# A change to a kernel

A Trainium2 kernel in Tile for eight cores. Each change is traced through the code before it is run; then its result is given, and at the end why.

## The inputs

From the reference program:

~~~python
kernel_name = 'mk_cond_resid_d2_seqx_r2_08221c'
~~~

The reference program's inputs, by name, type and shape, before any split over the cores:

~~~text
x: bfloat16 [4, 1024, 1024]
cond_2048: bfloat16 [4, 1024]
L0_cond_W_emb: bfloat16 [1024, 2048]
L0_cond_b_emb: bfloat16 [2048]
L0_cond_g_norm: bfloat16 [1024]
L0_cond_W_qkv: bfloat16 [1024, 3072]
L0_cond_g_q: bfloat16 [64]
L0_cond_g_k: bfloat16 [64]
L0_cond_W_out: bfloat16 [1024, 1024]
L1_cond_b: bfloat16 [1024]
~~~

## The kernel

This version passes the check below.

~~~python
import concourse.bass as bass
import concourse.tile as tile
from concourse import mybir
from concourse.libnrt import PhysicalAddress, get_dma_mask_from_physical, logical_to_physical_core_id
from concourse.masks import make_identity
BF = mybir.dt.bfloat16
F32 = mybir.dt.float32
A = mybir.AluOpType
AF = mybir.ActivationFunctionType
POOL = mybir.EngineType.Pool
SP = mybir.EngineType.SP
ALL = ("core_a", "core_b", "hbm")
PAIR = ("core_a", "core_b")
def input_shard_spec():
    return {
        "x": (PAIR, None, None),
        "L0_cond_W_emb": (None, ALL),
        "L0_cond_W_out": (None, "hbm"),
        "L1_cond_b": ("hbm",),
    }
def _target(arm, r):
    base = arm.logical - arm.logical % 8
    phys = logical_to_physical_core_id(base + r, arm.node_id_4)
    pa = PhysicalAddress.from_phys(phys, node_id=arm.node_id_4)
    return pa, get_dma_mask_from_physical(arm.pa.phys, phys)
def kernel(tc, ins, outs):
    nc = tc.nc
    x, cond = ins["x"], ins["cond_2048"]
    We, be = ins["L0_cond_W_emb"], ins["L0_cond_b_emb"]
    gn, Wqkv = ins["L0_cond_g_norm"], ins["L0_cond_W_qkv"]
    gq, gk = ins["L0_cond_g_q"], ins["L0_cond_g_k"]
    Wo, b1 = ins["L0_cond_W_out"], ins["L1_cond_b"]
    out = outs[0]
    pieces = [(0, 2), (256, 2), (512, 2), (768, 1), (896, 1)]
    gath = [nc.dram_tensor(f"gath{i}", [8, 128, n, 512], BF, kind="Internal") for i, (_, n) in enumerate(pieces)]
    qb = [(0, 256), (256, 256), (512, 256), (768, 128), (896, 128)]
    sq_blk = [(0, 512), (512, 256), (768, 128), (896, 128)]
    trips = [(0, 0, 4), (1, 0, 4), (2, 0, 4), (3, 0, 4), (4, 0, 3), (4, 3, 4)]
    pid = nc.partition_id()
    half = pid & 1
    ENG = mybir.EngineType
    with (
        tc.sbuf_pool(name="sb", bufs=1) as sb,
        tc.sbuf_pool(name="wk", bufs=2) as wk,
        tc.sbuf_pool(name="pt", bufs=3) as pt,
        tc.psum_pool(name="psS", bufs=2) as psS,
        tc.psum_pool(name="psA", bufs=4) as psA,
        tc.manual_schedule(engines={ENG.PE, ENG.Activation, ENG.DVE, ENG.Pool, ENG.SP}),
    ):
        ident = sb.tile([128, 128], BF, name="ident")
        rows = [sb.tile([128, 128], BF, name=f"rows{i}") for i in range(2)]
        We_s = sb.tile([128, 8, 256], BF, name="We_s")
        xt = [sb.tile([128, 1024], BF, name=f"xt{i}") for i in range(8)]
        W_s = [[sb.tile([128, 8, 256], BF, name=f"W{i}{j}") for j in range(2)] for i in range(2)]
        Wv = sb.tile([128, 8, 512], BF, name="Wv")
        Wo_s = [sb.tile([128, 4, 512], BF, name=f"Wo{i}") for i in range(2)]
        b1_s = sb.tile([128, 512], BF, name="b1_s")
        oT = [sb.tile([128, 4, n], BF, name=f"oT{i}") for i, (_, n) in enumerate(qb)]
        peer = [sb.tile([128, p1 - p0, qb[b][1]], BF, name=f"peer{i}") for i, (b, p0, p1) in enumerate(trips)]
        ssr = sb.tile([128, 8, 2], F32, name="ssr")
        ost = [sb.tile([128, n, 512], BF, name=f"ost{i}") for i, (_, n) in enumerate(pieces)]
        for t in rows:
            nc.vector.memset(t[:], 0.0)
        nc.scalar.dma_start(out=rows[0][0:32, :], in_=cond[:, :].rearrange("b (k c) -> (b k) c", c=128))
        nc.scalar.preload_act_table_set("natural_log_exp_and_others")
        nc.sync.dma_start(out=We_s[:], in_=We[:, :].rearrange("(k p) c -> p k c", p=128))
        nc.scalar.dma_start(out=rows[1][0:16, :], in_=be[:].rearrange("(r c) -> r c", c=128))
        nc.scalar.dma_start(out=rows[1][16:24, :], in_=gn[:].rearrange("(r c) -> r c", c=128))
        for w, g in enumerate((gq, gk)):
            nc.scalar.dma_start(
                out=rows[1][24 + w : 25 + w, :].rearrange("a (d c) -> a d c", d=2),
                in_=g[:].rearrange("(a d c) -> a d c", a=1, d=1).broadcast_to([1, 2, 64]),
            )
        xr = x[0, :, :].rearrange("(n p) d -> p n d", p=128)
        Wr = Wqkv[:, :].rearrange("(k p) c -> p k c", p=128)
        for i in range(4):
            nc.sync.dma_start(out=xt[i][:], in_=xr[:, i, :])
        for w in (1, 0):
            nc.sync.dma_start(out=W_s[w][0][:], in_=Wr[:, :, bass.ds(half * 512 + 1024 * w, 256)])
        for i in range(4, 8):
            nc.sync.dma_start(out=xt[i][:], in_=xr[:, i, :])
        nc.sync.dma_start(out=Wv[:], in_=Wr[:, :, bass.ds(half * 512 + 2048, 512)])
        for w in range(2):
            nc.sync.dma_start(out=W_s[w][1][:], in_=Wr[:, :, bass.ds(half * 512 + 1024 * w + 256, 256)])
        nc.sync.dma_start(
            out=Wo_s[0][:], in_=Wo[bass.ds(half * 512, 512), :].rearrange("(k p) c -> p k c", p=128)
        )
        nc.sync.dma_start(
            out=Wo_s[1][:], in_=Wo[bass.ds(512 - half * 512, 512), :].rearrange("(k p) c -> p k c", p=128)
        )
        nc.sync.dma_start(out=b1_s[:], in_=b1[:].rearrange("(a c) -> a c", a=1).broadcast_to([128, 512]))
        make_identity(nc, ident[:])
        e6 = sb.tile([128, 1], F32, name="e6")
        nc.vector.memset(e6[:], 1e-6)
        with tc.collective(
            replica_groups=[list(range(8))],
            shared_outs=[ssr[:], *[t[:] for t in peer], *[t[:, :, :, :] for t in gath]],
            sems=12,
        ) as cc:
            cps = psA.tile([128, 128], BF, name="cps", tag="acc")
            nc.tensor.transpose(cps[:], rows[0][:], ident[:])
            condT = sb.tile([128, 8, 4], BF, name="condT")
            nc.vector.tensor_copy(condT[:], cps[:, 0:32].rearrange("p (b k) -> p k b", b=4))
            eps = psA.tile([128, 2, 4], F32, name="eps", tag="acc")
            for c in range(2):
                for k in range(8):
                    nc.tensor.matmul(
                        eps[:, c, :],
                        We_s[:, k, 128 * c : 128 * c + 128],
                        condT[:, k, :],
                        start=(k == 0),
                        stop=(k == 7),
                    )
            ssm = sb.tile([128, 2, 4, 2], F32, name="ssm")
            nc.vector.tensor_copy(ssm[:], eps[:].unsqueeze(3).broadcast_to([128, 2, 4, 2]))
            inc = cc.remote_dma_broadcast_einops(
                ssr[:],
                ssm[:].rearrange("p c b d -> p c (b d)"),
                remote_sem=cc.sems[0],
                rearrange="R p c S -> S p R c",
            )
            cc.wait_inc(cc.sems[0], inc, acquire=[ssr[:]])
            vps = psA.tile([128, 128], BF, name="vps", tag="acc")
            nc.tensor.transpose(vps[:], rows[1][:], ident[:])
            vec = sb.tile([128, 26], F32, name="vec")
            ssx = sb.tile([128, 8], F32, name="ssx")
            rx = sb.tile([128, 8], F32, name="rx")
            xnT = sb.tile([128, 8, 1024], BF, name="xnT")
            dg = {}
            KO = (4, 5, 6, 7, 0, 1, 2, 3)
            def x_stats(i):
                scr = wk.tile([128, 1024], BF, name="scr", tag=f"scr{i % 2}", bufs=1)
                if i % 2 == 0:
                    nc.scalar.activation(scr[:], xt[i][:], AF.Square, accum_out=ssx[:, i : i + 1])
                else:
                    nc.vector.scalar_tensor_tensor(
                        scr[:], xt[i][:], 1.0, xt[i][:], A.mult, A.mult, accum_out=ssx[:, i : i + 1]
                    )
            def x_rms(i):
                sl = slice(i, i + 1)
                nc.scalar.activation(rx[:, sl], ssx[:, sl], AF.Ln, scale=1.0 / 1024, bias=e6[:])
                nc.scalar.activation(rx[:, sl], rx[:, sl], AF.Exp, scale=-0.5)
                dg[i] = wk.tile([128, 128], BF, name=f"dg{i}", tag="dg", bufs=8)
                if i % 4 in (1, 2):
                    nc.scalar.activation(dg[i][:], ident[:], AF.Identity, scale=rx[:, sl])
                else:
                    nc.vector.tensor_scalar(dg[i][:], ident[:], rx[:, sl], None, A.mult)
            def x_tr(ps, i, db):
                c = 128 * (i % 4)
                nc.tensor.matmul(
                    ps[:, c : c + 128], xt[i][:, 128 * db : 128 * db + 128], dg[i][:], start=True, stop=True
                )
            def x_mod(ps, th, db):
                dst = xnT[:, db, 512 * th : 512 * th + 512]
                if db % 2 == 0:
                    nc.vector.tensor_scalar(
                        dst, ps, s1[:, db : db + 1], ssb[:, 8 + db : 9 + db], A.mult, A.add
                    )
                else:
                    nc.scalar.activation(
                        dst, ps, AF.Identity, scale=s1[:, db : db + 1], bias=ssb[:, 8 + db : 9 + db]
                    )
            def x_banks(n):
                big = [psS.tile([128, 2, 512], F32, name="psxx", tag="S") for _ in range(2)]
                return [big[i // 2][:, i % 2, :] for i in range(4)] + [
                    psA.tile([128, 512], F32, name="psx", tag="acc")[:] for _ in range(n)
                ]
            x_stats(0)
            x_stats(1)
            nc.vector.tensor_copy(vec[:], vps[:, 0:26])
            x_rms(0)
            x_stats(2)
            x_stats(3)
            for i in range(1, 4):
                x_rms(i)
            ssb = sb.tile([128, 16], F32, name="ssb")
            nc.vector.tensor_tensor(ssb[:], ssr[:].rearrange("p r c -> p (r c)"), vec[:, 0:16], A.add)
            s1 = sb.tile([128, 8], F32, name="s1")
            nc.vector.scalar_tensor_tensor(s1[:], ssb[:, 0:8], 1.0, vec[:, 16:24], A.add, A.mult)
            psx = x_banks(4)
            for i in range(4):
                for db in KO:
                    x_tr(psx[db], i, db)
            for db in KO:
                x_mod(psx[db], 0, db)
            msk = sb.tile([128, 4], BF, name="msk")
            gg = sb.tile([128, 1], F32, name="gg")
            g8 = sb.tile([128, 1], F32, name="g8")
            nc.gpsimd.tensor_tensor(gg[:], vec[:, 24:25], vec[:, 25:26], A.mult)
            nc.gpsimd.tensor_scalar(g8[:], gg[:], 0.125, None, A.mult)
            nc.gpsimd.tensor_tensor(gg[:], gg[:], gg[:], A.mult)
            nc.gpsimd.memset(msk[:], 0.0)
            for hh in range(2):
                sl = slice(64 * hh, 64 * hh + 64)
                nc.gpsimd.memset(msk[sl, hh : hh + 1], 1.0)
                nc.gpsimd.tensor_copy(msk[sl, 2 + hh : 3 + hh], gg[sl, :])
            V = sb.tile([128, 8, 8, 65], BF, name="V")
            nc.gpsimd.memset(V[:, :, :, 64:65], 1.0)
            xpT = sb.tile([128, 4, 1027], BF, name="xpT")
            nc.gpsimd.memset(xpT[:, :, 0:3], 0.0)
            dgc = sb.tile([128, 4, 4, 128], BF, name="dgc")
            wc = sb.tile([128, 4, 4], F32, name="wc")
            def late_consts(m):
                if m == 0:
                    nc.gpsimd.tensor_copy(wc[:], condT[:, bass.ds((nc.gpsimd.partition_id() & 1) * 4, 4), :])
                    nc.gpsimd.tensor_scalar(wc[:, :, 3:4], wc[:, :, 3:4], 1.0, None, A.add)
                for j in range(4):
                    nc.gpsimd.tensor_scalar(dgc[:, m, j, :], ident[:], wc[:, m, j : j + 1], None, A.mult)
                blk = Wo_s[0][:, m, 128 * m : 128 * m + 128]
                nc.gpsimd.tensor_tensor(blk, blk, ident[:], A.add)
            qT = [sb.tile([128, 1024], BF, name=f"qT{p}") for p in range(4)]
            kT = [sb.tile([128, 1024], BF, name=f"kT{p}") for p in range(4)]
            rq = sb.tile([128, 2, 4, 4, 2], BF, name="rq")
            G = sb.tile([128, 2, 4, 4, 2], F32, name="G")
            raw, sq, rb = {}, {}, {}
            def U(p, w, th, late=False):
                ps = psA.tile([128, 512], F32, name="psq", tag="acc")
                for i, k in enumerate(KO):
                    nc.tensor.matmul(
                        ps[:],
                        W_s[w][p // 2][:, k, 128 * (p % 2) : 128 * (p % 2) + 128],
                        xnT[:, k, 512 * th : 512 * th + 512],
                        start=(i == 0),
                        stop=(i == 7),
                    )
                def evac():
                    sq[p, w, th] = wk.tile([128, 512], BF, name="sq", tag="sq", bufs=5)
                    raw[p, w, th] = wk.tile([128, 512], BF, name="raw", tag="raw", bufs=6)
                    nc.scalar.activation(sq[p, w, th][:], ps[:], AF.Square)
                    nc.vector.tensor_copy(raw[p, w, th][:], ps[:])
                if late:
                    return evac
                evac()
            def N1(p, w, th):
                n = 2 if w else 4
                ssq = psA.tile([128, 4, n], F32, name="ssq", tag="acc")
                for i in range(4):
                    nc.tensor.matmul(
                        ssq[:, i, :], sq[p, w, th][:, 128 * i : 128 * i + 128], msk[:, 0:n], start=True, stop=True
                    )
                ln = wk.tile([128, 4, 2], F32, name="ln", tag="ln")
                nc.scalar.activation(ln[:], ssq[:, :, 0:2], AF.Ln, scale=1.0 / 64, bias=e6[:])
                if w:
                    r = wk.tile([128, 4, 2], BF, name="r", tag="r")[:]
                else:
                    r = rq[:, th, p, :, :]
                nc.scalar.activation(r, ln[:], AF.Exp, scale=-0.5)
                if not w:
                    nc.vector.tensor_copy(G[:, th, p, :, :], ssq[:, :, 2:4])
                rb[p, w, th] = wk.tile([128, 4, 2, 64], BF, name="rb", tag="rb", bufs=4)
                nc.gpsimd.tensor_copy(rb[p, w, th][:], r.unsqueeze(3).broadcast_to([128, 4, 2, 64]))
            def N2(p, w, th):
                R = psA.tile([128, 512], F32, name="R", tag="acc")
                for i in range(4):
                    nc.tensor.matmul(
                        R[:, 128 * i : 128 * i + 128], rb[p, w, th][:, i, :, :], ident[:], start=True, stop=True
                    )
                sl = slice(512 * th, 512 * th + 512)
                if w:
                    nc.vector.tensor_tensor(kT[p][:, sl], raw[p, w, th][:], R[:], A.mult)
                else:
                    nc.vector.scalar_tensor_tensor(qT[p][:, sl], raw[p, w, th][:], g8[:], R[:], A.mult, A.mult)
            def VU(t):
                ps = psA.tile([128, 512], F32, name="psv", tag="acc")
                for k in range(8):
                    nc.tensor.matmul(
                        ps[:],
                        xnT[:, k, 128 * t : 128 * t + 128],
                        Wv[:, k, :],
                        start=(k == 0),
                        stop=(k == 7),
                    )
                nc.vector.tensor_copy(V[:, t, :, 0:64], ps[:].rearrange("p (h d) -> p h d", h=8))
            PT = {}
            def S(p, s, kts):
                q0, n = sq_blk[s]
                if (p, s) not in PT:
                    g = {512: 1, 256: 2, 128: 4}[n]
                    t = pt.tile([128, g, 8, 2, n], BF, name="PT", tag="PT")
                    for a in range(g):
                        PT[p + a, s] = t[:, a]
                g = 512 // n
                for k0 in kts[::g]:
                    ps = psS.tile([128, 2, g, n], F32, name="S", tag="S")
                    for j in range(g):
                        for hh in range(2):
                            sl = slice(64 * hh, 64 * hh + 64)
                            nc.tensor.matmul(
                                ps[:, hh, j, :],
                                kT[p][sl, 128 * (k0 + j) : 128 * (k0 + j) + 128],
                                qT[p][sl, q0 : q0 + n],
                                start=True,
                                stop=True,
                            )
                    nc.scalar.activation(
                        PT[p, s][:, k0 : k0 + g, :, :].rearrange("p j h q -> p h j q"), ps[:], AF.Exp
                    )
            def SH(p, b):
                S(p, 0, (2 * b, 2 * b + 1))
            def SQ(p, s, b):
                S(p, s, tuple(range(4 * b, 4 * b + 4)))
            o_t = {}
            def PV(p, b):
                q0, n = qb[b]
                s = max(i for i, (r, _) in enumerate(sq_blk) if r <= q0)
                c0, n = q0 - sq_blk[s][0], n // 128
                o = o_t[p, b] = wk.tile([128, 2, 128], BF, name="o", tag="o", bufs=4)
                for hh in range(2):
                    ps = psA.tile([128, 2, 65], F32, name="pso", tag="acc")
                    for a in range(n):
                        for kt in range(8):
                            nc.tensor.matmul(
                                ps[:, a, :],
                                PT[p, s][:, kt, hh, c0 + 128 * a : c0 + 128 * a + 128],
                                V[:, kt, 2 * p + hh, :],
                                start=(kt == 0),
                                stop=(kt == 7),
                            )
                    rc = wk.tile([128, 2, 1], F32, name="rc", tag="rc")
                    nc.vector.reciprocal(rc[:, 0:n, :], ps[:, 0:n, 64:65])
                    nc.vector.tensor_tensor(
                        o[:, 0:n, 64 * hh : 64 * hh + 64],
                        ps[:, 0:n, 0:64],
                        rc[:, 0:n, :].broadcast_to([128, n, 64]),
                        A.mult,
                    )
            def OT(p, b):
                n = qb[b][1]
                tp = psA.tile([128, 256], BF, name="tp", tag="acc")
                for a in range(n // 128):
                    nc.tensor.transpose(tp[:, 128 * a : 128 * a + 128], o_t[p, b][:, a, :], ident[:])
                nc.vector.tensor_copy(oT[b][:, p, :], tp[:, 0:n])
            def send_o(i):
                b, p0, p1 = trips[i]
                for arm in tc.SwitchCoreId([POOL], n=128):
                    pa, mask = _target(arm, (arm.logical % 8) ^ 1)
                    cc.remote_dma(
                        peer[i][:],
                        oT[b][:, p0:p1, :],
                        remote_sem=cc.sems[1 + i],
                        pid=pa.pnc,
                        routing_id=pa.rid,
                        dma_engine_mask=mask,
                    )
                    cc.wait_inc(cc.sems[1 + i], bin(mask).count("1"), acquire=[peer[i][:]])
            ops = {}
            pe_half = nc.tensor.partition_id() & 1
            def OPa(b, m, np=4):
                t0, n = qb[b]
                ps = ops[b, m] = psA.tile([128, 512], F32, name="psu", tag="acc")
                ms = slice(128 * m, 128 * m + 128)
                for p in range(np):
                    nc.tensor.matmul(ps[:, 0:n], Wo_s[0][:, p, ms], oT[b][:, p, :], start=(p == 0), stop=False)
                for i in range(n // 128):
                    nc.tensor.matmul(
                        ps[:, 128 * i : 128 * i + 128],
                        xt[t0 // 128 + i][:, bass.ds(pe_half * 512 + 128 * m, 128)],
                        ident[:],
                        start=False,
                        stop=False,
                    )
            def OPb(i, m):
                b, p0, p1 = trips[i]
                t0, n = qb[b]
                ps = ops[b, m]
                ms = slice(128 * m, 128 * m + 128)
                for p in range(p0, p1):
                    nc.tensor.matmul(ps[:, 0:n], Wo_s[1][:, p, ms], peer[i][:, p - p0, :], start=False, stop=(p == 3))
                if p1 == 4:
                    nc.vector.tensor_copy(xpT[:, m, 3 + t0 : 3 + t0 + n], ps[:, 0:n])
            def OPc(b, m):
                n = qb[b][1]
                nc.tensor.matmul(
                    ops[b, m][:, 0:n], Wo_s[0][:, 3, 128 * m : 128 * m + 128], oT[b][:, 3, :], start=False, stop=False
                )
            def OP(b, m):
                OPa(b, m)
                OPb(b, m)
            def CV(t):
                for pc, (r0, n) in enumerate(pieces):
                    if r0 <= 128 * t < r0 + 128 * n:
                        break
                i = t - r0 // 128
                ps = psA.tile([128, 512], F32, name="psc", tag="acc")
                t0 = 128 * t
                for m in range(4):
                    for j in range(4):
                        nc.tensor.matmul(
                            ps[:, 128 * m : 128 * m + 128],
                            xpT[:, m, t0 + j : t0 + j + 128],
                            dgc[:, m, j, :],
                            start=(j == 0),
                            stop=(j == 3),
                        )
                nc.vector.tensor_tensor(ost[pc][:, i, :], ps[:], b1_s[:], A.add)
            cva = {}
            def CVV(pc):
                t0 = pieces[pc][0]
                y = cva[pc] = wk.tile([128, 4, 256], BF, name="cvy", tag="cvy", bufs=1)
                acc = wk.tile([128, 2, 256], F32, name="cvacc", tag="cvacc", bufs=1)
                for m in range(4):
                    tap = lambda j: xpT[:, m, t0 + j : t0 + j + 256]
                    a0 = acc[:, m % 2, :]
                    nc.vector.tensor_scalar(a0, tap(0), wc[:, m, 0:1], None, A.mult)
                    for j in range(1, 4):
                        nc.vector.scalar_tensor_tensor(
                            y[:, m, :] if j == 3 else a0, tap(j), wc[:, m, j : j + 1], a0, A.mult, A.add
                        )
            def CVT(pc):
                for i in range(2):
                    ps = psA.tile([128, 512], BF, name="psc", tag="acc")
                    for m in range(4):
                        nc.tensor.transpose(
                            ps[:, 128 * m : 128 * m + 128], cva[pc][:, m, 128 * i : 128 * i + 128], ident[:]
                        )
                    nc.vector.tensor_tensor(ost[pc][:, i, :], ps[:], b1_s[:], A.add)
            def send_out(pc):
                r0, n = pieces[pc]
                orows = out[:, r0 : r0 + 128 * n, :].rearrange("b (i p) (h c) -> b h p i c", p=128, h=2)
                sem = cc.sems[7 + pc]
                for arm in tc.SwitchCoreId([POOL, SP], n=128):
                    r = arm.logical % 8
                    if r:
                        pa, mask = _target(arm, 0)
                        cc.remote_dma(
                            gath[pc][r, :, :, :],
                            ost[pc][:],
                            remote_sem=sem,
                            pid=pa.pnc,
                            routing_id=pa.rid,
                            dma_engine_mask=mask,
                        )
                    else:
                        tot = sum(
                            bin(get_dma_mask_from_physical(_target(arm, k)[0].phys, arm.pa.phys)).count("1")
                            for k in range(1, 8)
                        )
                        nc.sync.dma_start(out=orows[0, 0], in_=ost[pc][:])
                        cc.wait_inc(sem, tot, acquire=[gath[pc][:, :, :, :]])
                        nc.sync.dma_start(out=orows[0, 1], in_=gath[pc][1, :, :, :])
                        for bb in range(1, 4):
                            if n == 1:
                                nc.sync.dma_start(
                                    out=out[bb, r0 : r0 + 128, :].rearrange("p (h c) -> p h c", h=2),
                                    in_=gath[pc][2 * bb : 2 * bb + 2, :, 0, :].rearrange("h p c -> p h c"),
                                )
                            else:
                                for h in range(2):
                                    nc.sync.dma_start(out=orows[bb, h], in_=gath[pc][2 * bb + h, :, :, :])
            e1 = U(0, 1, 0, True)
            e2 = U(0, 0, 0, True)
            e3 = U(1, 1, 0, True)
            for i in range(4, 8):
                x_stats(i)
            x_rms(4)
            x_rms(5)
            x_rms(6)
            x_rms(7)
            e1()
            psx = x_banks(0)
            for db in range(4):
                for i in range(4, 8):
                    x_tr(psx[db], i, db)
            e2()
            e3()
            N1(0, 1, 0)
            N1(0, 0, 0)
            for db in range(4):
                x_mod(psx[db], 1, db)
            def x_late(db):
                ps = psA.tile([128, 512], F32, name="psx", tag="acc")
                for i in range(4, 8):
                    x_tr(ps, i, db)
                x_mod(ps[:], 1, db)
            U(1, 0, 0)
            x_late(4); x_late(5)
            N2(0, 1, 0)
            VU(0)
            N2(0, 0, 0)
            x_late(6); x_late(7)
            VU(1)
            SH(0, 0); U(0, 1, 1); N1(1, 1, 0); N1(1, 0, 0)
            SH(0, 1); U(1, 1, 1); N1(0, 1, 1); N2(1, 1, 0)
            VU(2); N2(0, 1, 1); N2(1, 0, 0)
            SH(0, 2); VU(3); N1(1, 1, 1)
            SH(0, 3); VU(4); U(2, 1, 0); N2(1, 1, 1)
            SH(1, 0); VU(5); N1(2, 1, 0)
            SH(1, 1); U(2, 0, 0); VU(6); N2(2, 1, 0)
            SH(1, 2); U(2, 1, 1); VU(7); N1(2, 0, 0)
            SH(1, 3); N1(2, 1, 1); PV(0, 0); N2(2, 0, 0)
            late_consts(0)
            SH(2, 0); PV(0, 1); U(3, 1, 0); N2(2, 1, 1)
            SH(2, 1); U(3, 0, 0); N1(3, 1, 0); OT(0, 0)
            SH(2, 2); U(3, 1, 1); N1(3, 0, 0); N2(3, 1, 0); OT(0, 1)
            late_consts(1)
            SH(2, 3); PV(1, 0); N1(3, 1, 1); N2(3, 0, 0)
            SH(3, 0); PV(1, 1); N2(3, 1, 1); OT(1, 0)
            late_consts(2)
            SH(3, 1); U(0, 0, 1); OT(1, 1)
            SH(3, 2); U(1, 0, 1); N1(0, 0, 1)
            late_consts(3)
            SH(3, 3); PV(2, 0); U(2, 0, 1); N1(1, 0, 1); N2(0, 0, 1)
            SQ(0, 1, 0); U(3, 0, 1); N1(2, 0, 1); OT(2, 0); N2(1, 0, 1)
            SQ(0, 1, 1); PV(2, 1); PV(3, 0); N1(3, 0, 1); N2(2, 0, 1); OT(2, 1); OT(3, 0)
            send_o(0)
            SQ(1, 1, 0); PV(3, 1); N2(3, 0, 1)
            SQ(1, 1, 1); OP(0, 0); OT(3, 1)
            send_o(1)
            SQ(2, 1, 0); OP(0, 1); PV(0, 2)
            SQ(2, 1, 1); OP(0, 2); OP(0, 3)
            CVV(0)
            SQ(3, 1, 0); OP(1, 0); OT(0, 2); PV(1, 2); OP(1, 1)
            SQ(3, 1, 1); OP(1, 2); OT(1, 2); OP(1, 3)
            CVT(0)
            send_out(0)
            CVV(1)
            SQ(0, 2, 0); PV(2, 2)
            SQ(0, 2, 1)
            SQ(1, 2, 0); OT(2, 2); PV(3, 2)
            SQ(1, 2, 1); CVT(1); OT(3, 2)
            send_o(2)
            send_out(1)
            SQ(2, 2, 0); PV(0, 3)
            SQ(2, 2, 1); OP(2, 0)
            SQ(3, 2, 0); PV(1, 3); OP(2, 1)
            SQ(3, 2, 1); OT(0, 3); OP(2, 2)
            SQ(0, 3, 0); PV(2, 3); OP(2, 3); OT(1, 3)
            CVV(2)
            SQ(0, 3, 1); PV(3, 3); OT(2, 3)
            SQ(1, 3, 0); OT(3, 3)
            send_o(3)
            SQ(1, 3, 1); PV(0, 4)
            SQ(2, 3, 0); CVT(2)
            send_out(2)
            SQ(2, 3, 1); PV(1, 4); OT(0, 4)
            SQ(3, 3, 0); OP(3, 0); OP(3, 1); OT(1, 4)
            SQ(3, 3, 1); PV(2, 4); OP(3, 2); OP(3, 3); OT(2, 4)
            send_o(4)
            OPa(4, 0, 3)
            PV(3, 4)
            CV(6)
            OT(3, 4)
            send_o(5)
            send_out(3)
            for m in range(1, 4):
                OPa(4, m, 3)
            for m in range(4):
                OPc(4, m)
                OPb(4, m)
            for m in range(4):
                OPb(5, m)
            CV(7)
            send_out(4)
~~~

## The check

Each version is built for the chip and then run in the instruction-level simulator with its race detector on. The run must end, and the outputs must be finite and agree with the reference within bounds. A version can fail by a data race, a semaphore race, a deadlock, NaN or inf, wrong values, a read of memory that it has not written, or a refusal by the build. The simulator fills memory that was never written with NaN and refuses most reads of bytes that still belong to an earlier tile. Tile gives a tile its slot at its first write; tiles of one tag take their slots in the order in which the code first writes them, while other ready work may be reordered; a deadlock over slots is found when the kernel is built.

## Change 1, to the kernel above

~~~diff
--- before.py
+++ after.py
@@ -49,7 +49,7 @@
     ):
         ident = sb.tile([128, 128], BF, name="ident")
         rows = [sb.tile([128, 128], BF, name=f"rows{i}") for i in range(2)]
-        We_s = sb.tile([128, 8, 256], BF, name="We_s")
+        We_s = wk.tile([128, 8, 256], BF, name="We_s", tag="We", bufs=1)
         xt = [sb.tile([128, 1024], BF, name=f"xt{i}") for i in range(8)]
         W_s = [[sb.tile([128, 8, 256], BF, name=f"W{i}{j}") for j in range(2)] for i in range(2)]
         Wv = sb.tile([128, 8, 512], BF, name="Wv")
@@ -58,7 +58,7 @@
         oT = [sb.tile([128, 4, n], BF, name=f"oT{i}") for i, (_, n) in enumerate(qb)]
         peer = [sb.tile([128, p1 - p0, qb[b][1]], BF, name=f"peer{i}") for i, (b, p0, p1) in enumerate(trips)]
         ssr = sb.tile([128, 8, 2], F32, name="ssr")
-        ost = [sb.tile([128, n, 512], BF, name=f"ost{i}") for i, (_, n) in enumerate(pieces)]
+        ost = [None, None] + [sb.tile([128, n, 512], BF, name=f"ost{i + 2}") for i, (_, n) in enumerate(pieces[2:])]
         for t in rows:
             nc.vector.memset(t[:], 0.0)
         nc.scalar.dma_start(out=rows[0][0:32, :], in_=cond[:, :].rearrange("b (k c) -> (b k) c", c=128))
@@ -394,18 +394,20 @@
                         )
                 nc.vector.tensor_tensor(ost[pc][:, i, :], ps[:], b1_s[:], A.add)
             cva = {}
-            def CVV(pc):
+            ost01 = wk.tile([128, 2, 2, 512], BF, name="ost01", tag="We", bufs=1)
+            ost[0:2] = ost01[:, 0], ost01[:, 1]
+            def CVV(pc, m):
                 t0 = pieces[pc][0]
-                y = cva[pc] = wk.tile([128, 4, 256], BF, name="cvy", tag="cvy", bufs=1)
-                acc = wk.tile([128, 2, 256], F32, name="cvacc", tag="cvacc", bufs=1)
-                for m in range(4):
-                    tap = lambda j: xpT[:, m, t0 + j : t0 + j + 256]
-                    a0 = acc[:, m % 2, :]
-                    nc.vector.tensor_scalar(a0, tap(0), wc[:, m, 0:1], None, A.mult)
-                    for j in range(1, 4):
-                        nc.vector.scalar_tensor_tensor(
-                            y[:, m, :] if j == 3 else a0, tap(j), wc[:, m, j : j + 1], a0, A.mult, A.add
-                        )
+                if m == 0:
+                    cva[pc] = wk.tile([128, 4, 256], BF, name="cvy", tag=f"scr{pc % 2}", bufs=1)
+                acc = wk.tile([128, 256], F32, name="cvacc", tag="cvacc", bufs=2)
+                for j in range(4):
+                    src = xpT[:, m, t0 + j : t0 + j + 256]
+                    if j == 0:
+                        nc.vector.tensor_scalar(acc[:], src, wc[:, m, 0:1], None, A.mult)
+                    else:
+                        dst = cva[pc][:, m, :] if j == 3 else acc[:]
+                        nc.vector.scalar_tensor_tensor(dst, src, wc[:, m, j : j + 1], acc[:], A.mult, A.add)
             def CVT(pc):
                 for i in range(2):
                     ps = psA.tile([128, 512], BF, name="psc", tag="acc")
@@ -414,6 +416,9 @@
                             ps[:, 128 * m : 128 * m + 128], cva[pc][:, m, 128 * i : 128 * i + 128], ident[:]
                         )
                     nc.vector.tensor_tensor(ost[pc][:, i, :], ps[:], b1_s[:], A.add)
+            def OV(b, m):
+                OP(b, m)
+                CVV(b, m)
             def send_out(pc):
                 r0, n = pieces[pc]
                 orows = out[:, r0 : r0 + 128 * n, :].rearrange("b (i p) (h c) -> b h p i c", p=128, h=2)
@@ -501,48 +506,45 @@
             late_consts(3)
             SH(3, 3); PV(2, 0); U(2, 0, 1); N1(1, 0, 1); N2(0, 0, 1)
             SQ(0, 1, 0); U(3, 0, 1); N1(2, 0, 1); OT(2, 0); N2(1, 0, 1)
-            SQ(0, 1, 1); PV(2, 1); PV(3, 0); N1(3, 0, 1); N2(2, 0, 1); OT(2, 1); OT(3, 0)
+            SQ(0, 1, 1); PV(3, 0); PV(2, 1); N1(3, 0, 1); N2(2, 0, 1); OT(3, 0)
             send_o(0)
-            SQ(1, 1, 0); PV(3, 1); N2(3, 0, 1)
-            SQ(1, 1, 1); OP(0, 0); OT(3, 1)
+            SQ(1, 1, 0); OT(2, 1); PV(3, 1); N2(3, 0, 1)
+            SQ(1, 1, 1); OV(0, 0); OT(3, 1)
             send_o(1)
-            SQ(2, 1, 0); OP(0, 1); PV(0, 2)
-            SQ(2, 1, 1); OP(0, 2); OP(0, 3)
-            CVV(0)
-            SQ(3, 1, 0); OP(1, 0); OT(0, 2); PV(1, 2); OP(1, 1)
-            SQ(3, 1, 1); OP(1, 2); OT(1, 2); OP(1, 3)
-            CVT(0)
+            PV(0, 2)
+            SQ(2, 1, 0); OV(0, 1); OT(0, 2)
+            SQ(2, 1, 1); OV(0, 2); PV(1, 2)
+            SQ(3, 1, 0); OV(0, 3); OT(1, 2)
+            SQ(3, 1, 1); OV(1, 0); PV(2, 2)
+            SQ(0, 2, 0); OT(2, 2); CVT(0)
             send_out(0)
-            CVV(1)
-            SQ(0, 2, 0); PV(2, 2)
-            SQ(0, 2, 1)
-            SQ(1, 2, 0); OT(2, 2); PV(3, 2)
-            SQ(1, 2, 1); CVT(1); OT(3, 2)
+            SQ(0, 2, 1); OV(1, 1)
+            SQ(1, 2, 0); PV(3, 2)
+            SQ(1, 2, 1); OV(1, 2); OT(3, 2)
             send_o(2)
+            SQ(2, 2, 0); PV(0, 3)
+            SQ(2, 2, 1); OV(1, 3); OT(0, 3)
+            SQ(3, 2, 0); PV(1, 3)
+            SQ(3, 2, 1); CVT(1); OT(1, 3)
             send_out(1)
-            SQ(2, 2, 0); PV(0, 3)
-            SQ(2, 2, 1); OP(2, 0)
-            SQ(3, 2, 0); PV(1, 3); OP(2, 1)
-            SQ(3, 2, 1); OT(0, 3); OP(2, 2)
-            SQ(0, 3, 0); PV(2, 3); OP(2, 3); OT(1, 3)
-            CVV(2)
-            SQ(0, 3, 1); PV(3, 3); OT(2, 3)
-            SQ(1, 3, 0); OT(3, 3)
+            SQ(0, 3, 0); PV(2, 3); OV(2, 0)
+            SQ(0, 3, 1); PV(3, 3); OT(2, 3); OT(3, 3)
             send_o(3)
-            SQ(1, 3, 1); PV(0, 4)
-            SQ(2, 3, 0); CVT(2)
+            SQ(1, 3, 0); OV(2, 1); PV(0, 4)
+            SQ(1, 3, 1); OV(2, 2)
+            SQ(2, 3, 0); OT(0, 4); OV(2, 3)
+            SQ(2, 3, 1); PV(1, 4)
+            SQ(3, 3, 0); OP(3, 0); OT(1, 4); CVT(2)
             send_out(2)
-            SQ(2, 3, 1); PV(1, 4); OT(0, 4)
-            SQ(3, 3, 0); OP(3, 0); OP(3, 1); OT(1, 4)
-            SQ(3, 3, 1); PV(2, 4); OP(3, 2); OP(3, 3); OT(2, 4)
+            SQ(3, 3, 1); PV(2, 4); OP(3, 1); OT(2, 4)
             send_o(4)
-            OPa(4, 0, 3)
+            OP(3, 2); OP(3, 3)
             PV(3, 4)
             CV(6)
             OT(3, 4)
             send_o(5)
             send_out(3)
-            for m in range(1, 4):
+            for m in range(4):
                 OPa(4, m, 3)
             for m in range(4):
                 OPc(4, m)
~~~

### Trace

1. The hunks in order.
   - `We_s` moves from pool `sb` to `wk`, tag `We`, `bufs=1`. Shape is unchanged.
   - `ost` keeps its own tiles only for pieces 2 to 4; entries 0 and 1 start as `None`.
   - `ost01`, [128, 2, 2, 512] BF in tag `We`, fills `ost[0:2]`.
   - `CVV(pc)` becomes `CVV(pc, m)`. `cvy` moves to tag `scr{pc % 2}`; `cvacc` becomes [128, 256] F32 with two slots.
   - `OV(b, m)` is added: `OP` then `CVV`.
   - The tail schedule is reordered: PV, OT, OP, CVT and sends move, and the first `OPa(4, 0, 3)` joins the later loop.

2. Sizes. `We_s` holds 8·256·2 = 4096 bytes per partition, and `ost01` holds 2·2·512·2 = 4096. `scr` holds 1024·2 = 2048, and `cvy` 4·256·2 = 2048. `cvacc` was 2·256·4 = 2048 in one slot; it is now two slots of 1024. Two separate 2048-byte `ost` tiles and the old `cvy` slot go away, so SBUF use falls.

3. Are the names right? `enumerate(pieces[2:])` builds tiles of n = 2, 1, 1, and they land at list indices 2, 3 and 4. `CVT(2)` uses `ost[2]`; `CV(6)` uses `ost[3]`; `CV(7)` uses `ost[4]`. `ost[0:2] = ost01[:, 0], ost01[:, 1]` runs when the body is traced, before any `CVT` call. Each entry is a [128, 2, 512] view, and `ost[pc][:, i, :]` slices it again. `PT[p + a, s] = t[:, a]`, sliced later, is the same construction. No `None` is read.

4. Could `ost01` land on live `We_s` bytes? The readers of `We_s` are the 16 `eps` matmuls at the start. The first write of `ost01` is the `tensor_tensor` of `CVT(0)`. Its slot comes from the release of `We_s`, which depends on all its accessors, so the DVE write waits for PE. The `We_s` load is ordered before those matmuls. Nothing later reads `We_s`, and no third tile uses the tag. `CVT(1)` writes half 1 while `send_out(0)` may still read half 0: the bytes are disjoint. If the tracking were coarser it would add only a wait on a send that depends on nothing after it in core order.

5. `cvy` slots. Tag `scr0` serves `scr` of i = 0, 2, 4, 6, then `cvy` of piece 0, then of piece 2. Tag `scr1` serves the odd stats, then piece 1. The critical overlap is `OV(1, 0)` before `CVT(0)`: piece 1 goes to `scr1`, so piece 0 stays intact. Piece 2's first write is in `OV(2, 0)`, after `CVT(0)` has transposed piece 0. No slot waits on a later instruction. All four m slices of `cva[0]` exist before `CVT(0)`: `OV(0, 0)`, `OV(0, 1)`, `OV(0, 2)`, `OV(0, 3)` all precede it. For piece 1, `OV(1, 3)` precedes `CVT(1)`; for piece 2, `OV(2, 3)` precedes `CVT(2)`.

6. The taps. `src = xpT[:, m, t0 + j : t0 + j + 256]`; `OPb` writes columns 3+t0 to 3+t0+255.
   - First: t0 = 0 reads 0 to 258; columns 0 to 2 are memset, 3 to 258 come from `OP(0, m)`.
   - Middle: t0 = 256 reads 256 to 514; 256 to 258 come from `OP(0, m)`, issued before `OP(1, m)` for each m.
   - Last: t0 = 512 reads 512 to 770; 512 to 514 come from `OP(1, m)`.
   - `CV(6)` reads 768 to 898, written by `OP(2, m)` and `OP(3, m)`, all four m of each before it.

   Reading per m needs no other m. The arithmetic for j = 0 to 3 keeps the old order: multiply into `acc`, two in-place adds, the last into `y`. VectorE read-after-write between these is a Tile dependency. `wc` comes from `late_consts(0)`, far earlier.

7. PT slots: three slots, eight tiles in order (0,0), (1,0), (2,0), (3,0), then p = 0-1 of s=1, p = 2-3 of s=1, s=2, s=3. `SQ(2, 1, 0)` needs (2,0) free: `PV(2, 0)` and `PV(2, 1)` come before it. `SQ(0, 2, 0)` needs (3,0): `PV(3, 0)` and `PV(3, 1)` are earlier. `SQ(0, 3, 0)` needs p = 0-1 of s=1: `PV(0, 2)` and `PV(1, 2)` are earlier. No cycle.

8. Does each PV read written PT? `PV(0, 2)` follows `SQ(0, 1, 1)`; `PV(1, 2)` follows `SQ(1, 1, 1)`; `PV(2, 2)` follows `SQ(2, 1, 1)`; `PV(3, 2)` follows `SQ(3, 1, 1)`. `PV(0, 3)` and `PV(1, 3)` follow `SQ(1, 2, 1)`; `PV(2, 3)` and `PV(3, 3)` follow `SQ(3, 2, 1)`. `PV(0, 4)` follows `SQ(0, 3, 1)`, `PV(1, 4)` `SQ(1, 3, 1)`, `PV(2, 4)` `SQ(2, 3, 1)`, `PV(3, 4)` `SQ(3, 3, 1)`. The `o` tag of four slots holds at most two live tiles: pairs such as `PV(2, 3); PV(3, 3)` are followed by both OT calls.

9. Sends. `send_o(0)` needs the four OT of b = 0; `OT(3, 0)` is just before it. `OT(2, 1)` moved past it, but belongs to b = 1, and precedes `send_o(1)`. `send_o(2)` follows `OT(3, 2)`, `send_o(3)` follows `OT(3, 3)`, `send_o(4)` follows `OT(2, 4)`. `OV(0, 0)` follows `send_o(0)`, `OV(1, 0)` `send_o(1)`, `OV(2, 0)` `send_o(2)`, `OP(3, 0)` `send_o(3)`.

10. Cross-core cycle? The send order is still o0, o1, out0, o2, out1, o3, out2, o4, o5, out3, out4. If core 0 stalls in `send_out(0)`, other cores need only `CVT(0)`; the work before it (including `OV(1, 0)`) needs o0 and o1, already sent. `CVT(1)` needs o1, and PE work before it needs at most o2. `CVT(2)` sits behind `OP(3, 0)`, which needs o3, issued before out2. `CV(6)` needs o3 only. Semaphores 7+pc and 1+i keep one use each, with unchanged counts.

11. PSUM. Tag `acc` has four slots; each `OP` is evacuated at once. The last loop opens four `OPa(4, m, 3)` accumulators together. `OT(3, 4)` and `CV(6)` come before, so their slots are freed by DVE work already queued. `OPc`, `OPb(4)` and `OPb(5)` allocate nothing, and `CV(7)` follows the evacuations. Each accumulator owns a bank, so the Trainium skill's PSUM warning about two groups clearing each other's written bits does not apply here. Peak stays at four.

12. Weighing: every moved read has its writer earlier, and all slot waits point backwards. The riskiest new access is `cvy` of piece 1 while piece 0 is unread, closed by `tag=f"scr{pc % 2}"`. Next is `ost01` over `We_s`, closed by the release in tag `We`. The forecast is a pass.

Verdict before the run: it passes the check (chance of passing: 90 in 100).

### Result

The version passed the check.

## Why change 1 passed

A near version deadlocked:

~~~text
concourse.bass_interp.DeadlockException: Deadlock detected!
Tile cvy_2253 (needed by I-2258, InstTensorScalarPtr from kernel.py::408) is waiting for a slot of tag 'cvy' (without tag= or offset=, a tile's tag is its name) of pool 'wk' (bufs=1); all of that tag's slots are held by cvy_1784.
If the tiles on a line above must be live at the same time, raise bufs= for their tag or give some of them another tag.
Core 0, ins I-2278, InstReciprocal from kernel.py::320 deadlocked waiting for instruction I-2258, InstTensorScalarPtr from kernel.py::408 to start in instruction I-2278
[cut]
~~~

From that version to this one:

~~~diff
--- before.py
+++ after.py
@@ -50,5 +50,5 @@
         ident = sb.tile([128, 128], BF, name="ident")
         rows = [sb.tile([128, 128], BF, name=f"rows{i}") for i in range(2)]
-        We_s = sb.tile([128, 8, 256], BF, name="We_s")
+        We_s = wk.tile([128, 8, 256], BF, name="We_s", tag="We", bufs=1)
         xt = [sb.tile([128, 1024], BF, name=f"xt{i}") for i in range(8)]
         W_s = [[sb.tile([128, 8, 256], BF, name=f"W{i}{j}") for j in range(2)] for i in range(2)]
@@ -59,5 +59,5 @@
         peer = [sb.tile([128, p1 - p0, qb[b][1]], BF, name=f"peer{i}") for i, (b, p0, p1) in enumerate(trips)]
         ssr = sb.tile([128, 8, 2], F32, name="ssr")
-        ost = [sb.tile([128, n, 512], BF, name=f"ost{i}") for i, (_, n) in enumerate(pieces)]
+        ost = [None, None] + [sb.tile([128, n, 512], BF, name=f"ost{i + 2}") for i, (_, n) in enumerate(pieces[2:])]
         for t in rows:
             nc.vector.memset(t[:], 0.0)
@@ -395,8 +395,10 @@
                 nc.vector.tensor_tensor(ost[pc][:, i, :], ps[:], b1_s[:], A.add)
             cva = {}
+            ost01 = wk.tile([128, 2, 2, 512], BF, name="ost01", tag="We", bufs=1)
+            ost[0:2] = ost01[:, 0], ost01[:, 1]
             def CVV(pc, m):
                 t0 = pieces[pc][0]
                 if m == 0:
-                    cva[pc] = wk.tile([128, 4, 256], BF, name="cvy", tag="cvy", bufs=1)
+                    cva[pc] = wk.tile([128, 4, 256], BF, name="cvy", tag=f"scr{pc % 2}", bufs=1)
                 acc = wk.tile([128, 256], F32, name="cvacc", tag="cvacc", bufs=2)
                 for j in range(4):
~~~

The most fragile place is the second `cvy`. The tail traces `OV(1, 0)`, which first writes `cva[1]`, before `CVT(0)`, whose transposes read `cva[0]`. Two such tiles are therefore live together. `tag=f"scr{pc % 2}"` puts piece 0 in `scr0` and piece 1 in `scr1`. The `scr` tiles of `x_stats` in those tags are written long before and read by nothing, and piece 2 first writes `scr0` in `OV(2, 0)`, after `CVT(0)`.

The near version used `tag="cvy", bufs=1`. Its message has `cvy_2253`, needed by the tensor-scalar I-2258, waiting for a slot held by `cvy_1784`: likely piece 1 and piece 0. Reciprocal I-2278, likely in `PV(2, 2)`, waits for I-2258 to start. `OT(2, 2)` needs that PV's output and precedes `CVT(0)` on TensorE, so the reader that would free the slot stays behind the waiter.

The deciding rule is in the message: a tile waits while its tag's slots are all held. That near version gave no program. The original kernel also had one `cvy` slot, but there `CVT(0)` stood before `CVV(1)`, and `CVT(1)` before `CVV(2)`. The `We`/`ost01` lines do not bear on this fault.

On a chip. No chip run of this version is shown, and a pass in the simulator leaves that open.

The trace in hindsight. The forecast was right. Step 5 decided it: it names `OV(1, 0)` before `CVT(0)` and closes it with the two `scr` tags; the near message confirms that this was the danger.

Step 10 is false in "`CV(6)` needs o3 only". It reads columns 768 to 898, and 768 to 770 come from `OP(2, m)`, which reads `peer[2]`, so o2 is needed as well; step 6 says as much. Since `send_o(2)` precedes `send_o(3)`, the conclusion stands.

The recount agrees elsewhere: 16 `eps` matmuls, eight PT tiles, at most two live `o` tiles, four `acc` slots. Step 4's fallback about coarser tracking is a guess. The pass settles the cross-core deadlock doubts for the simulator only.

To carry over. When a schedule change traces the first write of a tag's next tile before the last read of the present one, count the live tiles against `bufs`, or check that alternating tags free each slot before its reuse.
